# A change to a kernel

A Trainium2 kernel in Tile for eight cores. Each change is traced through the code before it is run; then its result is given, and at the end why.

## The reference

~~~python
import numpy as np
import jax
import jax.numpy as jnp
def _softmax(x, axis=-1):
    return jax.nn.softmax(x, axis=axis)
def _gelu(x):
    return jax.nn.gelu(x, approximate=True)
def _silu(x):
    return jax.nn.silu(x)
def _sigmoid(x):
    return jax.nn.sigmoid(x)
def _layernorm(x, axis=-1, eps=1e-05):
    m = jnp.mean(x, axis=axis, keepdims=True)
    v = jnp.var(x, axis=axis, keepdims=True)
    return (x - m) / jnp.sqrt(v + eps)
def _scatter_add(tgt, idx, src, axis=0):
    return tgt.at[idx].add(src)
def _segment_sum(src, seg, n):
    return jax.ops.segment_sum(src, seg, n)
kernel_name = 'mk_recurrent_d1_jaxref_r4_aa4fe6'
def setup_float32(seed: int=0):
    np.random.seed(seed)
    _w = jnp.asarray
    def _L0_attn_setup():
        import jax, jax.numpy as jnp
        import numpy as np
        D_MODEL = 512
        N_HEADS = 16
        SEQ_LEN = 512
        BATCH = 2
        BIAS_MAX = 8.0
        def alibi_bias(n_heads, seq_len, dtype):
            pos = jnp.arange(1 - seq_len, 1, dtype=dtype)
            m = jnp.arange(1, n_heads + 1, dtype=dtype) * (BIAS_MAX / n_heads)
            slopes = 1.0 / 2.0 ** m
            return pos[None, :] * slopes[:, None]
        key = jax.random.key(0)
        k1, k2, k3 = jax.random.split(key, 3)
        s = 1.0 / np.sqrt(D_MODEL)
        x = jax.random.normal(k1, (BATCH, SEQ_LEN, D_MODEL), dtype=jnp.float32)
        Wqkv = jax.random.normal(k2, (3 * D_MODEL, D_MODEL), dtype=jnp.float32) * s
        b_qkv = jnp.zeros((3 * D_MODEL,), dtype=jnp.float32)
        Wout = jax.random.normal(k3, (D_MODEL, D_MODEL), dtype=jnp.float32) * s
        b_out = jnp.zeros((D_MODEL,), dtype=jnp.float32)
        return {'x': x, 'Wqkv': Wqkv, 'b_qkv': b_qkv, 'Wout': Wout, 'b_out': b_out}
    _L0_attn_in = _L0_attn_setup()
    def _L0_ffn_setup():
        import jax, jax.numpy as jnp
        import numpy as np
        DIM = 512
        HIDDEN = 2048
        NUM_EXPERTS = 2
        BATCH, SEQ = (4, 256)
        key = jax.random.key(0)
        k1, k2, k3, k4 = jax.random.split(key, 4)
        x = jax.random.normal(k1, (BATCH, SEQ, DIM), dtype=jnp.float32)
        w_router = jax.random.normal(k2, (NUM_EXPERTS, DIM), dtype=jnp.float32) * (1.0 / np.sqrt(DIM))
        w_fc = jax.random.normal(k3, (NUM_EXPERTS, HIDDEN, DIM), dtype=jnp.float32) * (1.0 / np.sqrt(DIM))
        w_proj = jax.random.normal(k4, (NUM_EXPERTS, DIM, HIDDEN), dtype=jnp.float32) * (1.0 / np.sqrt(HIDDEN))
        return {'x': x, 'w_router': w_router, 'w_fc': w_fc, 'w_proj': w_proj}
    _L0_ffn_in = _L0_ffn_setup()
    _d = {'L0_attn_x': _L0_attn_in['x'], 'L0_attn_Wqkv': _L0_attn_in['Wqkv'], 'L0_attn_b_qkv': _L0_attn_in['b_qkv'], 'L0_attn_Wout': _L0_attn_in['Wout'], 'L0_attn_b_out': _L0_attn_in['b_out'], 'L0_ffn_w_router': _L0_ffn_in['w_router'], 'L0_ffn_w_fc': _L0_ffn_in['w_fc'], 'L0_ffn_w_proj': _L0_ffn_in['w_proj']}
    _x0 = _d['L0_attn_x']
    _d['L0_attn_x'] = jax.random.normal(jax.random.fold_in(jax.random.key(0), 1), (8, 512, 512), dtype=_x0.dtype)
    del _x0
    return _d
def reference_float32(L0_attn_x, L0_attn_Wqkv, L0_attn_b_qkv, L0_attn_Wout, L0_attn_b_out, L0_ffn_w_router, L0_ffn_w_fc, L0_ffn_w_proj):
    def _L0_attn_ref(x, Wqkv, b_qkv, Wout, b_out):
        import jax, jax.numpy as jnp
        import numpy as np
        D_MODEL = 512
        N_HEADS = 16
        SEQ_LEN = 512
        BATCH = 2
        BIAS_MAX = 8.0
        def alibi_bias(n_heads, seq_len, dtype):
            pos = jnp.arange(1 - seq_len, 1, dtype=dtype)
            m = jnp.arange(1, n_heads + 1, dtype=dtype) * (BIAS_MAX / n_heads)
            slopes = 1.0 / 2.0 ** m
            return pos[None, :] * slopes[:, None]
        B, S, D = x.shape
        H = N_HEADS
        hd = D // H
        scale = 1.0 / jnp.sqrt(jnp.asarray(hd, dtype=x.dtype))
        qkv = x @ Wqkv.T + b_qkv
        q, k, v = jnp.split(qkv, 3, axis=-1)
        q = q.reshape(B, S, H, hd)
        k = k.reshape(B, S, H, hd)
        v = v.reshape(B, S, H, hd)
        scores = jnp.einsum('bqhd,bkhd->bhqk', q, k) * scale
        bias = alibi_bias(H, S, x.dtype)
        scores = scores + bias[None, :, None, :]
        causal = jnp.tril(jnp.ones((S, S), dtype=bool))
        scores = jnp.where(causal[None, None, :, :], scores, jnp.asarray(-1000000000.0, dtype=x.dtype))
        p = jax.nn.softmax(scores, axis=-1)
        ctx = jnp.einsum('bhqk,bkhd->bqhd', p, v).reshape(B, S, D)
        return ctx @ Wout.T + b_out
    def _L0_ffn_ref(x, w_router, w_fc, w_proj):
        import jax, jax.numpy as jnp
        import numpy as np
        DIM = 512
        HIDDEN = 2048
        NUM_EXPERTS = 2
        BATCH, SEQ = (4, 256)
        bsz, seq, dim = x.shape
        num_experts = w_router.shape[0]
        x_flat = x.reshape(-1, dim)
        logits = x_flat @ w_router.T
        probs = jax.nn.softmax(logits, axis=-1)
        top_idx = jnp.argmax(probs, axis=-1)
        top_weight = jnp.take_along_axis(probs, top_idx[:, None], axis=1)[:, 0]
        h = jnp.einsum('nd,ehd->enh', x_flat, w_fc)
        a = jnp.square(jnp.where(h >= 0, h, 0.5 * h))
        expert_out = jnp.einsum('enh,edh->end', a, w_proj)
        mask = (top_idx[None, :] == jnp.arange(num_experts)[:, None]).astype(x.dtype)
        out = jnp.einsum('end,en->nd', expert_out, mask * top_weight[None, :])
        return out.reshape(bsz, seq, dim)
    x = L0_attn_x
    xn = _layernorm(x, axis=-1)
    s = _L0_attn_ref(xn, L0_attn_Wqkv, L0_attn_b_qkv, L0_attn_Wout, L0_attn_b_out)
    g = _silu(_L0_ffn_ref(xn, L0_ffn_w_router, L0_ffn_w_fc, L0_ffn_w_proj))
    x = x + s * g
    return x
_drawn_inputs = setup_float32
def setup_float32(seed=0):
    import zlib
    import numpy as np
    out = dict(_drawn_inputs(seed))
    spreads = {'L0_attn_b_qkv': (0.0, 0.1), 'L0_attn_b_out': (0.0, 0.1)}
    factors = {}
    for name, (base, spread) in spreads.items():
        noise = np.random.default_rng([zlib.crc32(name.encode()), seed]).standard_normal(out[name].shape)
        drawn = base * np.exp(spread * noise) if base else spread * noise
        out[name] = jnp.asarray(drawn.astype(out[name].dtype))
    for name, factor in factors.items():
        out[name] = (out[name] * factor).astype(out[name].dtype)
    return out
def setup_inputs():
    return {k: jnp.asarray(v).astype(jnp.bfloat16) for k, v in setup_float32(0).items()}
def reference(**inputs):
    out = reference_float32(**{k: v.astype(jnp.float32) for k, v in inputs.items()})
    return jax.tree.map(lambda v: v.astype(jnp.bfloat16), out)
~~~

## The kernel

This version passes the check below.

~~~python
import numpy as np
import concourse.bass as bass
from concourse import mybir
from concourse.kernels.custom_comms.operand import get_peer_info
from concourse.libnrt import PhysicalAddress
from concourse.replica_groups import logical_to_physical_core_id
BF = mybir.dt.bfloat16
F32 = mybir.dt.float32
F16 = mybir.dt.float16
I32 = mybir.dt.int32
ACT = mybir.ActivationFunctionType
ALU = mybir.AluOpType
AX = mybir.AxisListType
ET = mybir.EngineType
H = 16
NS = 576
def input_shard_spec():
    return {"L0_attn_x": (("core_a", "core_b", "hbm"), None, None)}
def _qwidth(h):
    return 128 if h < 2 else 256 if h < 4 else 512
def _exp_pieces():
    cols, table = {}, []
    for h in range(H):
        slope = 2.0 ** (-(h + 1) * 0.5)
        R = _qwidth(h)
        for kt in range(4):
            for a in range(0, 512, R):
                if a + R <= 128 * kt:
                    continue
                cols[h, kt, a] = len(table)
                k = 128 * kt + np.arange(128)
                table.append(slope * (k - (a + R / 2)))
    return cols, np.stack(table, 1).astype(np.float32)
EXP = {0: 0, 1: 0, 3: 1, 4: 1}
SLOT = {0: 0, 1: 128, 3: 320, 4: 448}
TBLK = {0: [0, 4], 1: [0, 1, 3, 4], 2: [0, 1, 2, 3, 4], 3: [0, 1, 2, 3, 4]}
def kernel(tc, ins, outs):
    nc = tc.nc
    x, wqkv, bqkv = ins["L0_attn_x"], ins["L0_attn_Wqkv"], ins["L0_attn_b_qkv"]
    wout, bout = ins["L0_attn_Wout"], ins["L0_attn_b_out"]
    wr, wfc, wproj = ins["L0_ffn_w_router"], ins["L0_ffn_w_fc"], ins["L0_ffn_w_proj"]
    out = outs[0]
    V, S, G, PE = nc.vector, nc.scalar, nc.gpsimd, nc.tensor
    ecols, etab = _exp_pieces()
    NE = etab.shape[1]
    p = np.arange(128)
    tok = p[:, None] + 128 * np.arange(4)[None, :]
    blk = np.stack([p, 128 + p, 256 + p % 64, 320 + p, 448 + p], 1)
    thr = np.tile(64.0 * np.arange(9)[None, :], (128, 1))
    slopes = np.tile((2.0 ** (-0.5 * np.arange(1, 17)))[None, :], (128, 1))
    f32c = np.concatenate([etab, 575.0 - tok, blk, thr, slopes, tok], 1).astype(np.float32)
    f16c = np.concatenate([np.eye(128), (p[:, None] < p[None, :])], 1).astype(np.float16)
    f32d = nc.inline_tensor(f32c, name="f32c")
    f16d = nc.inline_tensor(f16c, name="f16c")
    from contextlib import ExitStack
    with ExitStack() as st:
        cst = st.enter_context(tc.sbuf_pool(name="cst", bufs=1))
        wrk = st.enter_context(tc.sbuf_pool(name="wrk", bufs=2))
        psum = st.enter_context(tc.psum_pool(name="psum", bufs=1))
        def ps(tag, bufs, dtype=F32, shape=(128, 512)):
            return psum.tile(list(shape), dtype, name=tag, tag=tag, bufs=bufs)
        x_sb = cst.tile([128, 4, 512], BF, name="x_sb")
        for t in range(4):
            (nc.sync if t % 2 == 0 else S).dma_start(out=x_sb[:, t, :], in_=x[0, t * 128 : (t + 1) * 128, :])
        fc = cst.tile([128, f32c.shape[1]], F32, name="fc")
        hc = cst.tile([128, f16c.shape[1]], F16, name="hc")
        bqk = cst.tile([8, 128], BF, name="bqk")
        wr2 = cst.tile([2, 512], BF, name="wr2")
        brow = cst.tile([1, 1024], BF, name="brow")
        idb = cst.tile([128, 128], BF, name="idb")
        pm = cst.tile([2, 128], BF, name="pm")
        ones16 = cst.tile([128, 128], F16, name="ones16")
        onesb = cst.tile([128, 128], BF, name="onesb")
        zrow = cst.tile([64, 512], BF, name="zrow")
        sched = tc.manual_schedule(engines={ET.PE, ET.Pool, ET.SP})
        sched.__enter__()
        G.dma_start(out=wr2[:], in_=wr[:, :])
        G.dma_start(out=bqk[:], in_=bqkv[0:1024].rearrange("(t p) -> t p", p=128))
        G.memset(pm[:], 1.0)
        G.affine_select(out=pm[:], in_=pm[:], pattern=[[0, 128]], compare_op=ALU.is_ge, fill=-1.0, base=0, channel_multiplier=-1)
        G.memset(idb[:], 1.0)
        G.affine_select(out=idb[:], in_=idb[:], pattern=[[1, 128]], compare_op=ALU.is_equal, fill=0.0, base=0, channel_multiplier=-1)
        G.dma_start(out=brow[:, 0:512], in_=bqkv[1024:1536].unsqueeze(0))
        G.dma_start(out=hc[:], in_=f16d[:, :])
        G.dma_start(out=fc[:], in_=f32d[:, :])
        G.dma_start(out=brow[:, 512:1024], in_=bout[:].unsqueeze(0))
        G.memset(onesb[:], 1.0)
        G.memset(ones16[:], 1.0)
        G.memset(zrow[:], 0.0)
        ebias = fc[:, 0:NE]
        c575 = fc[:, NE : NE + 4]
        cblk = fc[:, NE + 4 : NE + 9]
        cthr = fc[:, NE + 9 : NE + 18]
        cslope = fc[:, NE + 18 : NE + 34]
        cqpos = fc[:, NE + 34 : NE + 38]
        id16 = hc[:, 0:128]
        tri16 = hc[:, 128:256]
        epst = cst.tile([128, 1], F32, name="epst")
        V.memset(epst[:], 1e-5)
        warm = cst.tile([128, 512], BF, name="warm")
        V.memset(warm[:], 0.0)
        wact = cst.tile([128, 1], F32, name="wact")
        S.activation(out=wact[:], in_=epst[:], func=ACT.Sqrt)
        woT = cst.tile([128, 4, 512], BF, name="woT")
        wfT = cst.tile([128, 2 * 4 * 2048], BF, name="wfT")
        wpT = cst.tile([128, 2 * 16 * 512], BF, name="wpT")
        xs = cst.tile([128, 4, NS], BF, name="xs")
        qT_all = cst.tile([128, 2048], BF, name="qT")
        kT_all = cst.tile([128, 2048], BF, name="kT")
        qT = [qT_all[:, g * 512 : g * 512 + 512] for g in range(4)]
        kT = [kT_all[:, g * 512 : g * 512 + 512] for g in range(4)]
        v_sb = cst.tile([128, 4, 512], BF, name="v_sb")
        s_sb = cst.tile([128, 4, 512], BF, name="s_sb")
        ctxT_all = cst.tile([128, 2048], BF, name="ctxT")
        ctxT = [ctxT_all[:, g * 512 : g * 512 + 512] for g in range(4)]
        ppT = [cst.tile([128, 512], BF, name=f"ppT{b}") for b in range(5)]
        hw = cst.tile([128, 4], F32, name="hw")
        early = late = cst
        dpool = st.enter_context(tc.tile_pool(name="dram", bufs=1, space=bass.MemoryType.DRAM))
        xs_d = dpool.tile([NS, 512], BF, name="xs_d")
        r0 = cst.tile([128, 4096], BF, name="r0", tag="r0")
        r1 = cst.tile([128, 4096], BF, name="r1", tag="r1")
        wqT = [v.rearrange("p (k n) -> p k n", k=4) for v in (r0[:, 0:2048], r0[:, 2048:4096], r1[:, 0:2048])]
        xnTa = r1[:, 2048:4096].rearrange("p (k n) -> p k n", k=4)
        for i, a, b in ((0, 128, 256), (1, 128, 256), (2, 0, 512), (0, 256, 512), (1, 256, 512), (0, 0, 128), (1, 0, 128)):
            nc.sync.dma_start_transpose(out=wqT[i][:, :, a:b], in_=wqkv[i * 512 + a : i * 512 + b, :])
        wf4 = wfT[:].rearrange("p (e k n) -> p e k n", e=2, k=4)
        wp4 = wpT[:].rearrange("p (e j n) -> p e j n", e=2, j=16)
        def load_fc(e):
            for q in range(4):
                r = slice(q * 512, q * 512 + 512)
                nc.sync.dma_start_transpose(out=wf4[:, e, :, r], in_=wfc[e, r, :])
        def load_proj(e, qs=(0, 1, 2, 3)):
            for q in qs:
                r = slice(q * 512, q * 512 + 512)
                nc.sync.dma_start_transpose(out=wp4[:, e, q * 4 : q * 4 + 4, :], in_=wproj[e, :, r])
        load_fc(0)
        xn = early.tile([128, 4, 512], BF, name="xn")
        mv = early.tile([128, 4, 2], F32, name="mv")
        rstd = early.tile([128, 4], F32, name="rstd")
        for i in range(9):
            w = ps("av", 2)
            PE.matmul(w[:], lhsT=warm[:, 0:128], rhs=warm[:], start=True, stop=True)
        wdp = ps("s", 4)
        PE.matmul(wdp[:], lhsT=pm[:], rhs=wr2[:], start=True, stop=True)
        wd = wdp[:]
        bvb = cst.tile([128, 512], BF, name="bvb")
        bob = cst.tile([128, 512], BF, name="bob")
        bqkT = cst.tile([128, 8], F32, name="bqkT")
        def bn(t):
            st6 = wrk.tile([128, 6], F32, name="st6")
            V.bn_stats(out=st6[:], in_=x_sb[:, t, :])
            V.bn_aggr(out=mv[:, t, :], in_=st6[:])
            S.activation(out=rstd[:, t : t + 1], in_=mv[:, t, 1:2], func=ACT.Sqrt, bias=epst[:])
        tps = {}
        def norm(t):
            V.reciprocal(out=rstd[:, t : t + 1], in_=rstd[:, t : t + 1])
            V.tensor_scalar(
                out=xn[:, t, :], in0=x_sb[:, t, :], scalar1=mv[:, t, 0:1], scalar2=rstd[:, t : t + 1],
                op0=ALU.subtract, op1=ALU.mult,
            )
            tps[t] = tp = ps("hp", 2, BF)
            for k in range(4):
                PE.transpose(tp[:, k * 128 : (k + 1) * 128], xn[:, t, k * 128 : (k + 1) * 128], idb[:])
            for i in range(2):
                w = ps("av", 2)
                PE.matmul(w[:], lhsT=warm[:, 0:128], rhs=warm[:], start=True, stop=True)
        def tcopy(t):
            S.copy(out=xnTa[:, :, t * 128 : (t + 1) * 128], in_=tps[t][:].rearrange("p (k q) -> p k q", k=4))
        dl = early.tile([128, 4], F32, name="dl")
        e0 = early.tile([128, 4], F16, name="e0")
        ne0 = early.tile([128, 4], F32, name="ne0")
        sc = early.tile([128, 5], F32, name="sc")
        sci = early.tile([128, 5], I32, name="sci")
        eoi = cst.tile([128, 10], I32, name="eoi")
        sc16 = early.tile([128, 4], F16, name="sc16")
        dn = early.tile([128, 1], F32, name="dn")
        with tc.manual_schedule(engines={ET.DVE, ET.Activation}):
            bn(0)
            bn(1)
            norm(0)
            bn(2)
            tcopy(0)
            norm(1)
            bn(3)
            tcopy(1)
            norm(2)
            tcopy(2)
            norm(3)
            tcopy(3)
            for t in range(4):
                junk = wrk.tile([128, 512], F32, name="th")
                V.scalar_tensor_tensor(
                    out=junk[:], in0=x_sb[:, t, :], scalar=mv[:, t, 0:1], in1=wd[:], op0=ALU.subtract, op1=ALU.mult,
                    accum_out=dl[:, t : t + 1],
                )
            S.activation(out=wact[:], in_=rstd[:, 3:4], func=ACT.Exp)
            V.tensor_tensor(out=dl[:], in0=dl[:], in1=rstd[:], op=ALU.mult)
            V.tensor_scalar(out=e0[:], in0=dl[:], scalar1=0.0, scalar2=None, op0=ALU.is_ge)
            V.tensor_scalar(out=ne0[:], in0=dl[:], scalar1=0.0, scalar2=None, op0=ALU.is_lt)
            V.tensor_tensor(out=sc[:, 0:4], in0=ne0[:], in1=c575, op=ALU.mult)
        bps = ps("av", 2, BF)
        PE.transpose(bps[:, 0:8], bqk[:], idb[0:8, 0:8])
        V.tensor_copy(out=bqkT[:], in_=bps[:, 0:8])
        bb = ps("av", 2)
        PE.matmul(bb[:], lhsT=onesb[0:1, :], rhs=brow[:, 0:512], start=True, stop=True)
        S.copy(out=bvb[:], in_=bb[:])
        def val(t):
            a = ps("av", 2)
            for k in range(4):
                PE.matmul(a[:], lhsT=xnTa[:, k, t * 128 : (t + 1) * 128], rhs=wqT[2][:, k, :], start=k == 0, stop=k == 3)
            V.tensor_tensor(out=v_sb[:, t, :], in0=a[:], in1=bvb[:], op=ALU.add)
        def qk(g, parts=(0, 1)):
            for which in parts:
                dst = (qT, kT)[which]
                a = ps("hp", 2)
                o = g * 128
                for k in range(4):
                    PE.matmul(a[:], lhsT=wqT[which][:, k, o : o + 128], rhs=xnTa[:, k, :], start=k == 0, stop=k == 3)
                bc = bqkT[:, which * 4 + g : which * 4 + g + 1]
                V.tensor_scalar(out=dst[g], in0=a[:], scalar1=bc, scalar2=None, op0=ALU.add)
        def reload_fc():
            for q in range(4):
                r = slice(q * 512, q * 512 + 512)
                nc.sync.dma_start_transpose(out=wf4[:, 0, :, r], in_=wfc[bass.ds(emid, 1), r, :].rearrange("e n k -> (e n) k"))
        def reload_proj():
            for q in range(4):
                r = slice(q * 512, q * 512 + 512)
                nc.sync.dma_start_transpose(out=wp4[:, 0, q * 4 : q * 4 + 4, :], in_=wproj[bass.ds(emid, 1), :, r].rearrange("e n k -> (e n) k"))
        scale = 32.0 ** -0.5
        fsum = cst.tile([128, 9], F32, name="fsum")
        pts = {}
        later = []
        def do_later(n):
            for f, c in later[:n]:
                f(c)
            del later[:n]
        pending = []
        def flush():
            while pending:
                pt = pending.pop()
                G.affine_select(
                    out=pt[:, :, 0:128], in_=pt[:, :, 0:128], pattern=[[0, 4], [1, 128]], compare_op=ALU.is_ge, fill=0.0,
                    base=0, channel_multiplier=-1,
                )
        def scores(g, kt):
            flush()
            q0 = 128 * kt
            pt = late.tile([128, 4, 512 - q0], BF, name=f"pt{kt}", bufs=2)
            sps = [ps("s", 4) for i in range(4)]
            for i in range(4):
                r = slice(32 * i, 32 * i + 32)
                PE.matmul(sps[i][:, q0:512], lhsT=kT[g][r, q0 : q0 + 128], rhs=qT[g][r, q0:512], start=True, stop=True)
            for i in range(4):
                h = 4 * g + i
                R = _qwidth(h)
                for a in range(0, 512, R):
                    lo, hi = max(a, q0), a + R
                    if hi <= lo:
                        continue
                    c = ecols[h, kt, a]
                    S.activation(
                        out=pt[:, i, lo - q0 : hi - q0], in_=sps[i][:, lo:hi], func=ACT.Exp, bias=ebias[:, c : c + 1], scale=scale
                    )
            pending.append(pt)
            pts[g, kt] = pt
        def av(g):
            flush()
            cp = ps("av", 2)
            dp = ps("av", 2)
            for kt in range(4):
                for i in range(4):
                    r = slice(32 * i, 32 * i + 32)
                    PE.matmul(dp[r, 128 * kt : 512], lhsT=onesb[:, 0:32], rhs=pts[g, kt][:, i, :], start=kt == 0, stop=kt == 3, tile_position=(0, 32 * i))
            for kt in range(4):
                for i in range(4):
                    h = 4 * g + i
                    r = slice(32 * i, 32 * i + 32)
                    PE.matmul(cp[r, 128 * kt : 512], lhsT=v_sb[:, kt, h * 32 : h * 32 + 32], rhs=pts[g, kt][:, i, :], start=kt == 0, stop=kt == 3, tile_position=(0, 32 * i))
            dsb = wrk.tile([128, 512], F32, name="dsb")
            csb = wrk.tile([128, 512], F32, name="csb")
            S.activation(out=dsb[:], in_=dp[:], func=ACT.Copy, accum_out=fsum[:, g : g + 1])
            S.copy(out=csb[:], in_=cp[:])
            def piece(c):
                r = slice(c * 128, c * 128 + 128)
                V.reciprocal(out=dsb[:, r], in_=dsb[:, r])
                G.tensor_tensor(out=ctxT[g][:, r], in0=csb[:, r], in1=dsb[:, r], op=ALU.mult)
            def total(c):
                junk = wrk.tile([128, 512], F32, name="csb")
                S.activation(out=junk[:], in_=dsb[:], func=ACT.Copy, accum_out=fsum[:, 4 + g : 5 + g])
            later.extend((piece, c) for c in range(4))
            later.append((total, 0))
        def exact_attention():
            iok = wrk.tile([128, 512], F32, name="th")
            G.iota(iok[:], pattern=[[1, 512]], base=0, channel_multiplier=0, allow_small_or_imprecise_dtypes=True)
            with tc.For_i(0, 4, 1) as g:
                kst = wrk.tile([128, 512], BF, name="lr", tag="lr")
                V.tensor_copy(out=kst[:], in_=kT_all[:, bass.ds(g * 512, 512)])
                vst = wrk.tile([128, 4, 128], BF, name="lm", tag="lm")
                V.tensor_copy(out=vst[:], in_=v_sb[:, :, bass.ds(g * 128, 128)])
                slp = wrk.tile([128, 4], F32, name="slp")
                V.tensor_copy(out=slp[:], in_=cslope[:, bass.ds(g * 4, 4)])
                with tc.For_i(0, 4, 1) as qt:
                    qst = wrk.tile([128, 128], BF, name="qst")
                    V.tensor_copy(out=qst[:], in_=qT_all[:, bass.ds(g * 512 + qt * 128, 128)])
                    qp = wrk.tile([128, 1], F32, name="qp")
                    V.tensor_copy(out=qp[:], in_=cqpos[:, bass.ds(qt, 1)])
                    cp = ps("av", 2)
                    for i in range(4):
                        r = slice(32 * i, 32 * i + 32)
                        sp = ps("s", 4)
                        PE.matmul(sp[:], lhsT=qst[r, :], rhs=kst[r, :], start=True, stop=True)
                        bt = wrk.tile([128, 512], F32, name="dsb")
                        V.tensor_scalar(out=bt[:], in0=iok[:], scalar1=qp[:], scalar2=-1e30, op0=ALU.is_gt, op1=ALU.mult)
                        V.scalar_tensor_tensor(out=bt[:], in0=iok[:], scalar=slp[:, i : i + 1], in1=bt[:], op0=ALU.mult, op1=ALU.add)
                        V.scalar_tensor_tensor(out=bt[:], in0=sp[:], scalar=scale, in1=bt[:], op0=ALU.mult, op1=ALU.add)
                        nm = wrk.tile([128, 1], F32, name="nm")
                        V.tensor_reduce(out=nm[:], in_=bt[:], axis=AX.X, op=ALU.max)
                        V.tensor_scalar(out=nm[:], in0=nm[:], scalar1=-1.0, scalar2=None, op0=ALU.mult)
                        den = wrk.tile([128, 1], F32, name="den")
                        S.activation(out=bt[:], in_=bt[:], func=ACT.Exp, bias=nm[:], accum_out=den[:])
                        V.reciprocal(out=den[:], in_=den[:])
                        pn = wrk.tile([128, 512], BF, name="u")
                        V.tensor_scalar(out=pn[:], in0=bt[:], scalar1=den[:], scalar2=None, op0=ALU.mult)
                        tp = ps("hp", 2, BF)
                        for kt in range(4):
                            PE.transpose(tp[:, kt * 128 : kt * 128 + 128], pn[:, kt * 128 : kt * 128 + 128], idb[:])
                        pT = wrk.tile([128, 512], BF, name="pT")
                        S.copy(out=pT[:], in_=tp[:])
                        for kt in range(4):
                            PE.matmul(
                                cp[r, 0:128], lhsT=vst[:, kt, r], rhs=pT[:, kt * 128 : kt * 128 + 128],
                                start=kt == 0, stop=kt == 3, tile_position=(0, 32 * i),
                            )
                    V.tensor_copy(out=ctxT_all[:, bass.ds(g * 512 + qt * 128, 128)], in_=cp[:, 0:128])
        def outproj(t):
            a = ps("s", 4)
            for g in range(4):
                PE.matmul(a[:], lhsT=ctxT[g][:, t * 128 : (t + 1) * 128], rhs=woT[:, g, :], start=g == 0, stop=g == 3)
            V.tensor_tensor(out=s_sb[:, t, :], in0=a[:], in1=bob[:], op=ALU.add)
            V.tensor_scalar(out=s_sb[:, t, :], in0=s_sb[:, t, :], scalar1=hw[:, t : t + 1], scalar2=None, op0=ALU.mult)
        def slots():
            rp = ps("av", 2)
            for t in range(4):
                for tt in range(t + 1):
                    PE.matmul(
                        rp[:, t : t + 1], lhsT=tri16 if tt == t else ones16[:], rhs=e0[:, tt : tt + 1], start=tt == 0, stop=tt == t
                    )
            for tt in range(4):
                PE.matmul(rp[:, 4:5], lhsT=ones16[:], rhs=e0[:, tt : tt + 1], start=tt == 0, stop=tt == 3)
            V.tensor_tensor(out=sc[:, 0:4], in0=sc[:, 0:4], in1=rp[:, 0:4], op=ALU.add)
            V.tensor_tensor(out=sc[:, 4:5], in0=cblk[:, 0:1], in1=rp[:, 4:5], op=ALU.add)
            V.tensor_copy(out=sci[:], in_=sc[:])
            eo = early.tile([128, 9], F32, name="eo")
            V.tensor_scalar(out=eo[:], in0=cthr, scalar1=rp[:, 4:5], scalar2=8192.0, op0=ALU.is_ge, op1=ALU.mult)
            V.tensor_copy(out=eoi[:, 0:9], in_=eo[:])
            V.tensor_scalar(out=eoi[:, 9:10], in0=cthr[:, 4:5], scalar1=rp[:, 4:5], scalar2=None, op0=ALU.is_ge)
            V.tensor_scalar(out=dn[:], in0=rp[:, 4:5], scalar1=256.0, scalar2=None, op0=ALU.subtract)
            V.tensor_tensor(out=dn[:], in0=dn[:], in1=dn[:], op=ALU.mult)
            V.tensor_scalar(out=fsum[:, 8:9], in0=dn[:], scalar1=4096.5, scalar2=1e30, op0=ALU.is_gt, op1=ALU.mult)
            V.tensor_copy(out=sc16[:], in_=sc[:, 0:4])
            scat = []
            for t in range(5):
                scat.append(G.indirect_dma_start(
                    out=xs_d[:, :], out_offset=bass.IndirectOffsetOnAxis(ap=sci[0 : 128 if t < 4 else 64, t : t + 1], axis=0),
                    in_=xn[:, t, :] if t < 4 else zrow[0:64, :], in_offset=None,
                ))
            for i in range(5):
                for j in range(i):
                    tc.declare_no_dep(scat[i].ins, scat[j].ins, reason="every slot is written once")
        with tc.manual_schedule(engines={ET.DVE}):
            qk(1, (0,))
            slots()
            qk(1, (1,))
        val(0)
        scores(1, 0)
        val(1)
        val(2)
        scores(1, 1)
        qk(2)
        scores(1, 2)
        val(3)
        scores(1, 3)
        qk(3)
        scores(2, 0)
        qk(0)
        av(1)
        scores(2, 1)
        load_proj(0, (0,))
        nc.sync.dma_start_transpose(out=xs[:, :, :], in_=xs_d[:, :])
        load_proj(0, (1, 2, 3))
        load_fc(1)
        load_proj(1)
        nc.sync.dma_start_transpose(out=woT[:, :, :], in_=wout[:, :])
        emid = nc.values_load(
            eoi[0:1, 9:10], engines=[ET.SP], min_val=0, max_val=1, skip_runtime_bounds_check_because="a comparison result",
        )
        scb = early.tile([128, 4, 128], F16, name="scb")
        G.tensor_copy(out=scb[:], in_=sc16[:].unsqueeze(2).to_broadcast([128, 4, 128]))
        def unpermuter():
            ab = early.tile([128, 4], F32, name="ab")
            V.tensor_scalar(out=ab[:], in0=dl[:], scalar1=-1.0, scalar2=None, op0=ALU.mult)
            V.tensor_tensor(out=ab[:], in0=ab[:], in1=dl[:], op=ALU.min)
            S.activation(out=ab[:], in_=ab[:], func=ACT.Exp)
            V.tensor_scalar(out=ab[:], in0=ab[:], scalar1=2.0, scalar2=2.0, op0=ALU.mult, op1=ALU.add)
            V.reciprocal(out=hw[:], in_=ab[:])
            bb = ps("av", 2)
            PE.matmul(bb[:], lhsT=onesb[0:1, :], rhs=brow[:, 512:1024], start=True, stop=True)
            S.copy(out=bob[:], in_=bb[:])
            srp = ps("av", 2)
            for t in range(4):
                PE.matmul(srp[:, t * 128 : (t + 1) * 128], lhsT=scb[:, t, :], rhs=id16, start=True, stop=True)
            srow = early.tile([128, 512], F16, name="srow")
            V.tensor_copy(out=srow[:], in_=srp[:])
            for b in range(5):
                V.tensor_scalar(out=ppT[b][:], in0=srow[:], scalar1=cblk[:, b : b + 1], scalar2=None, op0=ALU.is_equal)
        big = cst
        recv = []
        for i in range(4):
            rt = cst.tile([128, 4096 if i < 2 else 3584], BF, name=f"r{i}", tag=f"r{i}")[:, 0:3584]
            recv.append(rt.rearrange("p (r d) -> p r d", r=7) if i < 2 else rt.rearrange("p (r t d) -> p r t d", r=7, t=2))
        ysb, asb, yps = {}, {}, {}
        y_all = late.tile([128, 5 * 512], BF, name="y_all")
        for b in range(5):
            ysb[b] = y_all[:, b * 512 : b * 512 + 512]
        def fcg(b, jg):
            if jg == 0:
                asb[b] = late.tile([128, 16, 128], BF, name="a_sb", bufs=2)
            hp = ps("hp", 2)
            for jj in range(4):
                j = jg * 4 + jj
                for k in range(4):
                    PE.matmul(
                        hp[:, jj * 128 : (jj + 1) * 128], lhsT=wf4[:, EXP[b], k, j * 128 : (j + 1) * 128],
                        rhs=xs[:, k, SLOT[b] : SLOT[b] + 128], start=k == 0, stop=k == 3,
                    )
            hv = hp[:].rearrange("p (j q) -> p j q", j=4)
            lr = wrk.tile([128, 4, 128], BF, name="lr")
            lm = wrk.tile([128, 4, 128], BF, name="lm")
            if b == 3 or jg % 2:
                S.activation(out=lr[:], in_=hv, func=ACT.Abs, scale=0.5)
            else:
                V.tensor_scalar(out=lr[:], in0=hv, scalar1=0.5, scalar2=None, op0=ALU.mult)
            V.tensor_tensor(out=lm[:], in0=hv, in1=lr[:], op=ALU.max)
            G.tensor_tensor(out=asb[b][:, jg * 4 : jg * 4 + 4, :], in0=lm[:], in1=lm[:], op=ALU.mult)
        def proj(b, j0, j1):
            if j0 == 0:
                yps[b] = ps("av", 2)
            yp = yps[b]
            do_later(3)
            for j in range(j0, j1):
                PE.matmul(yp[:], lhsT=asb[b][:, j, :], rhs=wp4[:, EXP[b], j, :], start=j == 0, stop=j == 15)
            if j1 == 16:
                V.tensor_copy(out=ysb[b][:], in_=yp[:])
        def mid_fc(m):
            hp = ps("hp", 2)
            for k in range(4):
                for q in range(2):
                    PE.matmul(
                        hp[64 * q : 64 * q + 64, :], lhsT=xs[:, k, 256:320], rhs=wf4[:, 0, k, (2 * m + q) * 512 : (2 * m + q + 1) * 512],
                        start=k == 0, stop=k == 3, tile_position=(0, 64 * q),
                    )
            lr = wrk.tile([128, 512], BF, name="lr")
            lm = wrk.tile([128, 512], BF, name="lm")
            S.activation(out=lr[:], in_=hp[:], func=ACT.Abs, scale=0.5)
            V.tensor_tensor(out=lm[:], in0=hp[:], in1=lr[:], op=ALU.max)
            G.tensor_tensor(out=a2m[:, m, :], in0=lm[:], in1=lm[:], op=ALU.mult)
        def mid_turn():
            tp = ps("hp", 2, BF, (128, 1024))
            for m in range(2):
                for c in range(4):
                    o = (m * 4 + c) * 128
                    PE.transpose(tp[:, o : o + 128], a2m[:, m, c * 128 : c * 128 + 128], idb[:])
            S.copy(out=atm, in_=tp[:])
        a2m = xn[:, 0:2, :]
        atm = xn[:, 2:4, :].rearrange("p a b -> p (a b)")
        def mid_proj(c0, c1):
            yp = ps("av", 2)
            for n in range(8):
                m, c = divmod(n, 4)
                for q in range(2):
                    PE.matmul(
                        yp[64 * q : 64 * q + 64, 0 : c1 - c0], lhsT=atm[:, n * 128 + q * 64 : n * 128 + q * 64 + 64],
                        rhs=wp4[:, 0, (2 * m + q) * 4 + c, c0:c1], start=n == 0, stop=n == 7, tile_position=(0, 64 * q),
                    )
            if c0 == 256:
                S.copy(out=ysb[2][:, c0:c1], in_=yp[:, 0 : c1 - c0])
            else:
                V.tensor_copy(out=ysb[2][:, c0:c1], in_=yp[:, 0 : c1 - c0])
        def exact_experts():
            load_fc(0)
            load_proj(0)
            with tc.For_i(0, 2, 1) as u, tc.For_i(0, 2, 1) as v:
                ycs = bass.ds(u * 1536 + v * 512, 512)
                V.memset(y_all[:, ycs], 0.0)
                for w in range(2):
                    eh = wrk.tile([128, 1], I32, name="eh")
                    V.tensor_copy(out=eh[:], in_=eoi[:, bass.ds(u * 5 + v * 2 + w, 1)])
                    eo = nc.values_load(
                        eh[0:1, 0:1], engines=[ET.PE], min_val=0, max_val=8192,
                        skip_runtime_bounds_check_because="a comparison result times 8192",
                    )
                    xh = wrk.tile([128, 4, 64], BF, name="u")
                    V.tensor_copy(out=xh[:], in_=xs[:, :, bass.ds(u * 320 + v * 128 + w * 64, 64)])
                    a = late.tile([128, 16, 128], BF, name="a_sb", bufs=2)
                    G.memset(a[:], 0.0)
                    with tc.For_i(0, 16, 1) as j:
                        hp = ps("hp", 2)
                        hv = hp[:, 0:64]
                        for k in range(4):
                            PE.matmul(hv, lhsT=wfT[:, bass.ds(eo + (j * 128 + k * 2048), 128)], rhs=xh[:, k, :], start=k == 0, stop=k == 3)
                        lr = wrk.tile([128, 64], BF, name="lr")
                        lm = wrk.tile([128, 64], BF, name="lm")
                        S.activation(out=lr[:], in_=hv, func=ACT.Abs, scale=0.5)
                        V.tensor_tensor(out=lm[:], in0=hv, in1=lr[:], op=ALU.max)
                        af = a[:].rearrange("p j q -> p (j q)")
                        G.tensor_tensor(out=af[:, bass.ds(j * 128 + w * 64, 64)], in0=lm[:], in1=lm[:], op=ALU.mult)
                    yf = ps("av", 2)
                    for j in range(16):
                        PE.matmul(yf[:], lhsT=a[:, j, :], rhs=wpT[:, bass.ds(eo + j * 512, 512)], start=j == 0, stop=j == 15)
                    V.tensor_tensor(out=y_all[:, ycs], in0=yf[:], in1=y_all[:, ycs], op=ALU.add)
        ot = {}
        def gate(gp, t, c0, c1, o):
            n = c1 - c0
            th = wrk.tile([128, 512], F32, name="th")
            S.activation(out=th[:, 0:n], in_=gp[:, c0:c1], func=ACT.Tanh, scale=hw[:, t : t + 1])
            u = wrk.tile([128, 512], BF, name="u")
            V.scalar_tensor_tensor(out=u[:, 0:n], in0=th[:, 0:n], scalar=1.0, in1=gp[:, c0:c1], op0=ALU.add, op1=ALU.mult)
            V.tensor_tensor(out=u[:, 0:n], in0=u[:, 0:n], in1=s_sb[:, t, c0:c1], op=ALU.mult)
            V.tensor_tensor(out=o, in0=u[:, 0:n], in1=x_sb[:, t, c0:c1], op=ALU.add)
        def unperm(gp, t, blocks, first, last, c0=0, c1=512):
            for n, b in enumerate(blocks):
                PE.matmul(
                    gp[:, c0:c1], lhsT=ppT[b][:, t * 128 : (t + 1) * 128], rhs=ysb[b][:, c0:c1],
                    start=first and n == 0, stop=last and n == len(blocks) - 1,
                )
        def combine(t):
            gp = ps("s", 4)
            unperm(gp, t, TBLK[t], True, True)
            ot[t] = late.tile([128, 512], BF, name=f"o{t}")
            gate(gp, t, 0, 512, ot[t][:])
        dsched = tc.manual_schedule(engines={ET.DVE})
        dsched.__enter__()
        fcg(0, 0)
        fcg(0, 1)
        scores(2, 2)
        fcg(0, 2)
        fcg(0, 3)
        scores(2, 3)
        proj(0, 0, 8)
        scores(3, 0)
        proj(0, 8, 16)
        fcg(1, 0)
        scores(3, 1)
        fcg(1, 1)
        av(2)
        scores(3, 2)
        fcg(1, 2)
        fcg(1, 3)
        unpermuter()
        scores(3, 3)
        proj(1, 0, 8)
        scores(0, 0)
        proj(1, 8, 16)
        reload_fc()
        reload_proj()
        fcg(4, 0)
        scores(0, 1)
        av(3)
        fcg(4, 1)
        fcg(4, 2)
        scores(0, 2)
        fcg(4, 3)
        proj(4, 0, 8)
        scores(0, 3)
        proj(4, 8, 16)
        flush()
        fcg(3, 0)
        fcg(3, 1)
        av(0)
        pid = nc.sync.partition_id()
        with tc.collective(replica_groups=[list(range(8))], shared_outs=recv, sems=4) as cc:
            def send(i):
                for arm in tc.SwitchCoreId([ET.Pool], n=128):
                    rank = arm.logical % 8
                    base = arm.logical - rank
                    if rank == 0:
                        total = 0
                        for r in range(1, 8):
                            src = PhysicalAddress.from_phys(logical_to_physical_core_id(base + r, arm.node_id_4), node_id=arm.node_id_4)
                            total += bin(get_peer_info(src, arm.pa).peer_dma_mask).count("1")
                        cc.wait_entry_barrier(synchronizes=[recv[i]])
                        cc.wait_inc(cc.sems[i], total, acquire=[recv[i]])
                    else:
                        dst = PhysicalAddress.from_phys(logical_to_physical_core_id(base, arm.node_id_4), node_id=arm.node_id_4)
                        pi = get_peer_info(arm.pa, dst)
                        cc.remote_dma(
                            recv[i][:, rank - 1], ot[i][:], remote_sem=cc.sems[i], pid=pi.peer_pid,
                            routing_id=pi.peer_routing_id, dma_engine_mask=pi.peer_dma_mask,
                        )
            def store(i):
                with tc.If(pid == 0):
                    if i < 2:
                        ts = slice(i * 128, (i + 1) * 128)
                        nc.sync.dma_start(out=out[0, ts, :], in_=ot[i][:])
                        nc.sync.dma_start(out=out[1:8, ts, :].rearrange("r p d -> p r d"), in_=recv[i])
                    else:
                        cs = slice(256 * (i - 2), 256 * (i - 1))
                        nc.sync.dma_start(out=out[0, 256:512, cs].rearrange("(t p) d -> p t d", p=128), in_=ot[i][:])
                        for t in (2, 3):
                            nc.sync.dma_start(out=out[1:8, t * 128 : t * 128 + 128, cs].rearrange("r p d -> p r d"), in_=recv[i][:, :, t - 2, :])
            fcg(3, 2)
            do_later(1)
            fcg(3, 3)
            do_later(1)
            mid_fc(0)
            do_later(1)
            mid_fc(1)
            do_later(2)
            proj(3, 0, 8)
            mid_turn()
            do_later(len(later))
            fok = cst.tile([128, 9], F32, name="fok")
            fcnt = cst.tile([128, 1], F32, name="fcnt")
            V.tensor_scalar(out=fok[:], in0=fsum[:], scalar1=1e25, scalar2=0.0, op0=ALU.is_lt, op1=ALU.add, accum_out=fcnt[:])
            fc16 = cst.tile([128, 2], F16, name="fc16")
            V.tensor_copy(out=fc16[:, 0:1], in_=fcnt[:])
            V.tensor_tensor(out=fc16[:, 1:2], in0=fcnt[:], in1=fok[:, 8:9], op=ALU.subtract)
            fp = ps("s", 4)
            PE.matmul(fp[:, 0:2], lhsT=ones16[:], rhs=fc16[:], start=True, stop=True)
            flag = cst.tile([128, 2], I32, name="flag")
            V.tensor_copy(out=flag[:], in_=fp[:, 0:2])
            proj(3, 8, 16)
            good = nc.values_load(
                flag[0:1, 0:1], min_val=0, max_val=1152, skip_runtime_bounds_check_because="a count of at most 1152",
            )
            with tc.If(good < 1152):
                exact_experts()
                sane = nc.values_load(
                    flag[0:1, 1:2], min_val=0, max_val=1024, skip_runtime_bounds_check_because="a count of at most 1024",
                )
                with tc.If(sane < 1024):
                    exact_attention()
            outproj(0)
            outproj(1)
            combine(0)
            outproj(2)
            send(0)
            outproj(3)
            combine(1)
            store(0)
            send(1)
            gp = {(t, c0): ps("s", 4) for c0 in (0, 256) for t in (2, 3)}
            for c0 in (0, 256):
                for t in (2, 3):
                    unperm(gp[t, c0], t, (0, 1, 3, 4), True, False, c0, c0 + 256)
            store(1)
            for i, c0, c1 in ((2, 0, 256), (3, 256, 512)):
                ot[i] = late.tile([128, 2, 256], BF, name=f"o{i}")
            def last(i, c0, c1):
                for t in (2, 3):
                    unperm(gp[t, c0], t, (2,), False, True, c0, c1)
                    gate(gp[t, c0], t, c0, c1, ot[i][:, t - 2, :])
            mid_proj(0, 256)
            mid_proj(256, 512)
            last(2, 0, 256)
            send(2)
            last(3, 256, 512)
            send(3)
            store(2)
            store(3)
        dsched.__exit__(None, None, None)
        sched.__exit__(None, None, None)
~~~

## The check

Each version is built for the chip and then run in the instruction-level simulator with its race detector on. The run must end, and the outputs must be finite and agree with the reference within bounds. A version can fail by a data race, a semaphore race, a deadlock, NaN or inf, wrong values, a read of memory that it has not written, or a refusal by the build. The simulator fills memory that was never written with NaN and refuses most reads of bytes that still belong to an earlier tile. Tile gives a tile its slot at its first write; tiles of one tag take their slots in the order in which the code first writes them, while other ready work may be reordered; a deadlock over slots is found when the kernel is built.

## Change 1, to the kernel above

~~~diff
--- before.py
+++ after.py
@@ -488,8 +488,21 @@
             else:
                 V.tensor_copy(out=ysb[2][:, c0:c1], in_=yp[:, 0 : c1 - c0])
         def exact_experts():
-            load_fc(0)
-            load_proj(0)
+            with tc.For_i(0, 16, 1) as j:
+                for proj_w in (False, True):
+                    wn = wrk.tile([128, 4, 128], BF, name="lm")
+                    if proj_w:
+                        src = wproj[0, :, bass.ds(j * 128, 128)].rearrange("(c p) n -> p c n", p=128)
+                    else:
+                        src = wfc[0, bass.ds(j * 128, 128), :].rearrange("p (c n) -> p c n", c=4)
+                    nc.sync.dma_start(out=wn[:], in_=src)
+                    tp = ps("hp", 2, BF)
+                    for c in range(4):
+                        PE.transpose(tp[:, c * 128 : c * 128 + 128], wn[:, c, :], idb[:])
+                    if proj_w:
+                        S.copy(out=wpT[:, bass.ds(j * 512, 512)], in_=tp[:])
+                    else:
+                        S.copy(out=wf4[:, 0, :, bass.ds(j * 128, 128)], in_=tp[:].rearrange("p (c n) -> p c n", c=4))
             with tc.For_i(0, 2, 1) as u, tc.For_i(0, 2, 1) as v:
                 ycs = bass.ds(u * 1536 + v * 512, 512)
                 V.memset(y_all[:, ycs], 0.0)
@@ -632,14 +645,14 @@
             V.tensor_copy(out=flag[:], in_=fp[:, 0:2])
             proj(3, 8, 16)
             good = nc.values_load(
-                flag[0:1, 0:1], min_val=0, max_val=1152, skip_runtime_bounds_check_because="a count of at most 1152",
+                flag[0:1, 0:1], min_val=0, max_val=1153, skip_runtime_bounds_check_because="a count of at most 1152",
             )
-            with tc.If(good < 1152):
+            with tc.If(good < 1153):
                 exact_experts()
                 sane = nc.values_load(
                     flag[0:1, 1:2], min_val=0, max_val=1024, skip_runtime_bounds_check_because="a count of at most 1024",
                 )
-                with tc.If(sane < 1024):
+                with tc.If(sane < 1025):
                     exact_attention()
             outproj(0)
             outproj(1)
~~~

### Trace

1. The diff, hunk by hunk.
 - In `exact_experts`, `load_fc(0)` and `load_proj(0)` become a `For_i` of 16 trips. Each trip loads two `wn` tiles (name `lm`, [128,4,128] BF, pool `wrk`), runs four PE transposes each into a `hp` PSUM tile, and ends in `S.copy` to `wpT` columns `j*512..` or `wf4[:, 0, :, j*128..]`.
 - `good`: `max_val` goes from 1152 to 1153, and the condition from `good < 1152` to `good < 1153`.
 - `sane < 1024` becomes `sane < 1025`.

2. Conditions. `fcnt` adds nine 0/1 values per partition, and `ones16` sums 128 partitions, so `good` is at most 9*128 = 1152. The second column subtracts `fok[:, 8:9]`, so it is at most 1024. Both tests are therefore always true. Every core now runs `exact_experts` and `exact_attention`; the normal results are overwritten on every run.

3. New loop, fc half. `wn[p,c,n] = wfc[0, j*128+p, c*128+n]`. The transpose gives `tp[n, c*128+p]`, and the copy puts it at `wf4[n,0,c,j*128+p]`. The old transpose DMA put row h, column k*128+n at `wf4[n,0,k,h]`. j=0 fills h 0..127, j=7 fills 896..1023, j=15 fills 1920..2047. The layouts agree.

4. New loop, proj half. `wn[p,c,n] = wproj[0, c*128+p, j*128+n]`; after the transpose, `wpT[n, j*512 + c*128+p]`. That is hidden unit j*128+n against output column c*128+p, as `wp4[:, 0, j, :]` needs. j=15 ends at column 8191, below expert 1's 8192. The layouts agree.

5. Legality. The transpose writes BF into a BF PSUM tile of 1024 bytes per partition, inside a 2 KiB bank, in even contiguous runs. `idb` is BF, written once at the start. ScalarE reads PSUM and writes SBUF. The DMAs are plain, on SP, with a contiguous last dim and no cast. Element size and partitions fit.

6. Are slots safe? `lm` has two buffers and a trip takes two; `hp` likewise. Each `wn` is written by its DMA before PE reads it, and each `tp` by PE before ScalarE reads it. Earlier `lm` users are done with their G squares before a slot is taken again, and Tile orders that. The loop's back edge is a full barrier. No cycle is seen: each buffer's readers precede, in code, the next write to its slot.

7. Does the exact-experts body choose experts rightly? Slots: a token of expert 0 gets its rank, 0..n0-1; expert 1 gets `575 - tok` plus the preceding expert-0 count, so 575 downward to n0+64; zero rows fill n0..n0+63. Half block i covers 64i..64i+63, and `eoi[i]` is 8192 when 64i >= n0. Trips: u=0,v=0,w=0 uses `eoi[0]`, slots 0..63, `y_all` columns 0; u=0,v=1,w=1 uses `eoi[3]`, slots 192..255; u=1,v=1,w=1 uses `eoi[8]`, slots 512..575, columns 2048. A half holding expert-0 rows ends before n0+64, so no half mixes experts. The unused half of `a` is zeroed, so accumulating w=0 and w=1 is right.

8. The attention body. `qp` is p+128qt, the mask is -1e30 where key > query, the slope term differs from the reference by a constant per row, and `bt` minus its maximum goes through Exp. `pn` is divided by the sum, transposed, and multiplied with `vst[:, kt, r]`. `ctxT_all` at g*512+qt*128 is fully overwritten. `kT_all`, `qT_all` and `v_sb` are separate from the reused `r0` and `r1`. This agrees with the reference.

9. Who else uses the weights rewritten in steps 3 and 4? Half block 4, slots 256..319, is left out of `exact_experts` (index u*5+v*2+w skips 4). It belongs to `mid_fc`, `mid_turn`, `mid_proj`. `reload_fc` and `reload_proj` put expert `emid` into `wf4[:, 0]` and `wp4[:, 0]`, where `emid = eoi[0:1, 9:10]`, that is 256 >= n0.

10. Order there: `mid_fc(0)`, `mid_fc(1)` and `mid_turn()` precede the `If`, so `atm` holds activations of expert `emid`. `mid_proj(0, 256)` and `mid_proj(256, 512)` follow it and read `rhs=wp4[:, 0, (2 * m + q) * 4 + c, c0:c1]`. Does anything restore expert `emid` in between? No line after the loop writes `wp4`; the new loop has left `wproj[0]` there. With emid=0 the bytes equal what was there. With emid=1 the half block multiplies expert 1's activations by expert 0's projection. The replaced `load_proj(0)` also wrote expert 0, but that path ran only when `good` fell short.

11. Does it touch real tokens? With n0=250, expert 1 starts at slot 314, so slots 314..319 hold six tokens; with n0=240, sixteen. With n0>=256 none. Each core has 512 tokens of random normal input and a symmetric two-way router, so n0 scatters about 256 with a spread near 11. Eight cores all having n0>=256 has a chance of about half a percent. So some tens of rows of 4096 get a `ysb[2]` that has nothing to do with the reference.

12. Size of the error. An unrelated projection changes the gate by an amount of the gate's own order, times `s`, a few tenths: elements off by several tenths, some by more, in those rows. Over the whole output this is near 2 percent in norm. An elementwise bound would catch it; a loose bound on the norm alone might not.

13. Other places: the `th`, `u`, `dsb` and `lr` tiles used in the branch have no live earlier contents, since `do_later(len(later))` and `proj(3, 8, 16)` come first. `send` and `store` are unchanged; cores reach them later, and rank 0 waits on the same totals.

14. Weighing. The new transposing loop is right, and no race or cycle was found. The fault is a certain branch that leaves expert 0 in `wp4[:, 0]` before `mid_proj` reads it on cores with emid=1. The values stay finite, so the forecast is wrong values; the remaining doubt is the width of the bounds.

Verdict before the run: it gives wrong values (chance of passing: 27 in 100).

### Result

The version gave wrong values.

~~~text
AssertionError: relative error 3.417038e-02 > 2e-2
assert 0.0341703786420624 < 0.02
~~~

## Trying a fix

Step 10 found it: `mid_proj` reads `wp4[:, 0]` after the always-taken branch left expert 0 there, giving the message's 3.417038e-02 against 2e-2. Projecting the middle block before the branch uses expert `emid` without a second reload; `exact_experts` leaves `ysb[2]` alone.

~~~diff
--- before.py
+++ after.py
@@ -645,4 +645,6 @@
             V.tensor_copy(out=flag[:], in_=fp[:, 0:2])
             proj(3, 8, 16)
+            mid_proj(0, 256)
+            mid_proj(256, 512)
             good = nc.values_load(
                 flag[0:1, 0:1], min_val=0, max_val=1153, skip_runtime_bounds_check_because="a count of at most 1152",
@@ -675,6 +677,4 @@
                     unperm(gp[t, c0], t, (2,), False, True, c0, c1)
                     gate(gp[t, c0], t, c0, c1, ot[i][:, t - 2, :])
-            mid_proj(0, 256)
-            mid_proj(256, 512)
             last(2, 0, 256)
             send(2)
~~~

`atm` is ready after `mid_turn()`, and the reloaded projection is still in `wp4[:, 0]`. The two `av` buffers are free once block 3 and the attention copies are read. `exact_experts` writes only blocks 0, 1, 3 and 4 of `y_all`, so block 2 survives. No tile is added. The remaining risk is a second error in the exact bodies, since the measured error is somewhat above the trace's rough estimate of 2 percent. Chance of passing: 87 in 100.

The patched version passed the check.

The pass confirms the cause: with both `mid_proj` calls before the branch, nothing else had to change, though the patched version was not run on a chip. The patch cures the fault and adds no explicit wait. It gives up a placement: the middle block's projection no longer stands between `unperm` and `last`. All of change 1 stays.

## Why change 1 failed

A buffer filled by a run-time choice holds that choice only until its next writer, and Tile orders that writer without restoring the old contents; this follows from the code. Before the change, `load_proj(0)` left the same wrong weights, and only `with tc.If(good < 1152):` kept them from `mid_proj`; since the kernel passed, that branch was not taken on the cores that later gave the wrong rows. A chip would compute the same wrong rows, since the fault is in dataflow rather than timing; not run there.

The trace in hindsight. The forecast was right. Step 10 decided it, with step 2 making the branch certain; the counts of steps 2, 9 and 11 hold when recounted. Step 2's "the normal results are overwritten" is too wide: `ysb[2]` is not, as step 9 notes of half block 4. Step 12 was an estimate, "near 2 percent in norm", and the reported error was larger; the message does not say whether its limit bounds the norm. The patched version moves only the two `mid_proj` calls and passed, which on these inputs in the simulator settles the doubts about layouts, slots and the attention body in steps 3 to 8.

To carry over. When a change makes a fallback branch run always, list the buffers that it overwrites and check every later reader outside it, above all a computation that began before the branch with a run-time choice of weights and ends after it.
